# A change to a kernel

A Trainium2 kernel in Tile. Each change is traced through the code before it is run; then its result is given, and at the end why.

## The inputs

From the reference program:

~~~python
kernel_name = 'mk_metaformer_d2_conv_nchw128_0a6681'
~~~

The reference program's inputs, by name, type and shape:

~~~text
x: float32 [2, 128, 64, 64]
L0_conv_b1_offw: float32 [2, 128, 1, 1]
L0_conv_b1_offb: float32 [2]
L0_conv_b1_modw: float32 [1, 128, 1, 1]
L0_conv_b1_modb: float32 [1]
L0_conv_b1_regw: float32 [256, 128, 1, 1]
L0_conv_b1_gng: float32 [256]
L0_conv_b1_gnb: float32 [256]
L0_conv_b2_offw: float32 [2, 128, 1, 1]
L0_conv_b2_offb: float32 [2]
L0_conv_b2_modw: float32 [1, 128, 1, 1]
L0_conv_b2_modb: float32 [1]
L0_conv_b2_regw: float32 [256, 128, 1, 1]
L0_conv_b2_gng: float32 [256]
L0_conv_b2_gnb: float32 [256]
L0_conv_b3_offw: float32 [18, 128, 3, 3]
L0_conv_b3_offb: float32 [18]
L0_conv_b3_modw: float32 [9, 128, 3, 3]
L0_conv_b3_modb: float32 [9]
L0_conv_b3_regw: float32 [256, 128, 3, 3]
L0_conv_b3_gng: float32 [256]
L0_conv_b3_gnb: float32 [256]
L0_conv_b4_offw: float32 [98, 128, 7, 7]
L0_conv_b4_offb: float32 [98]
L0_conv_b4_modw: float32 [49, 128, 7, 7]
L0_conv_b4_modb: float32 [49]
L0_conv_b4_regw: float32 [256, 128, 7, 7]
L0_conv_b4_gng: float32 [256]
L0_conv_b4_gnb: float32 [256]
L0_conv_pool_w: float32 [256, 128, 1, 1]
L0_conv_pool_gng: float32 [256]
L0_conv_pool_gnb: float32 [256]
L0_conv_fuse_w: float32 [128, 1280, 1, 1]
L0_conv_fuse_gng: float32 [128]
L0_conv_fuse_gnb: float32 [128]
L0_ffn_router_w: float32 [128, 8]
L0_ffn_router_b: float32 [8]
L0_ffn_expert_w: float32 [8, 128, 128]
L0_ffn_expert_b: float32 [8, 128]
L1_conv_in_proj_w: float32 [512, 128]
L1_conv_dwconv_w: float32 [512, 1, 5, 5]
L1_conv_conv1d_w: float32 [256, 1, 4]
L1_conv_conv1d_b: float32 [256]
L1_conv_x_proj_w: float32 [40, 256]
L1_conv_dt_proj_w: float32 [256, 8]
L1_conv_dt_proj_b: float32 [256]
L1_conv_A_log: float32 [256, 16]
L1_conv_D: float32 [256]
L1_conv_out_proj_w: float32 [128, 256]
L1_conv_ca_fc1_w: float32 [16, 256]
L1_conv_ca_fc2_w: float32 [256, 16]
L1_conv_sa_conv_w: float32 [1, 2, 7]
L1_ffn_gate_w: float32 [64, 128]
L1_ffn_gate_b: float32 [64]
L1_ffn_weight1: float32 [64, 129, 512]
L1_ffn_weight2: float32 [64, 513, 128]
~~~

## The kernel

This version passes the check below. Parts that the changes do not touch are left out, as marked.

~~~python
import functools
from collections import deque
from contextlib import ExitStack
from itertools import chain
import concourse.bass as bass
import concourse.tile as tile
from concourse import mybir
from concourse._compat import with_exitstack
F32 = mybir.dt.float32
I32 = mybir.dt.int32
AF = mybir.ActivationFunctionType
ALU = mybir.AluOpType
AX = mybir.AxisListType
PSUM = bass.MemoryType.PSUM
ET = mybir.EngineType
DRAM = bass.MemoryType.DRAM
P = 128
B = 2
C = 128
H = W = 64
N = H * W
NT = N // P
GT = 4
OT = 2
CH = 10
HT = 30
NG = NT // GT
BRANCH = [(1, 0), (1, 0), (3, 1), (7, 3)]
TAPS = [(j, ky, kx, p) for j, (k, p) in enumerate(BRANCH) for ky in range(k) for kx in range(k)]
NTAP = len(TAPS)
FIRST = [0, 1, 2, 11]
# ... lines 32 to 36 left out
HID = 512
DS = 16
LC = 512
# ... lines 40 to 49 left out
class Env:
    def __init__(self, tc, ctx, d):
        self.tc, self.nc, self.d = tc, tc.nc, d
        cp = ctx.enter_context(tc.tile_pool(name="const", bufs=1))
        nc = self.nc
        self.ident = cp.tile([P, P], F32, name="ident")
        nc.sync.dma_start(out=self.ident, in_=d["c_ident"])
        self.gm16 = cp.tile([P, P], F32, name="gm16")
        nc.scalar.dma_start(out=self.gm16, in_=d["c_gm16"])
        self.gm8 = cp.tile([P, P], F32, name="gm8")
        nc.scalar.dma_start(out=self.gm8, in_=d["c_gm8"])
        self.zero = cp.tile([P, 512], F32, name="zero")
        nc.vector.memset(self.zero, 0.0)
# ... lines 63 to 68 left out
def token_norm_gen(env, pool, tag, src, dst, eps):
# ... lines 70 to 73 left out
    for j in range(GT):
        nc.vector.bn_stats(st[:, j, :], src[:, j, :])
        nc.vector.bn_aggr(mv[:, j, :], st[:, j, :])
    yield from rstd_gen(nc, rs, mv[:, :, 1], eps)
    for j in range(GT):
        nc.vector.tensor_scalar(
            dst[:, j, :], src[:, j, :], mv[:, j, 0:1], rs[:, j : j + 1], ALU.subtract, ALU.mult
        )
    yield
def token_norm(*args):
    for _ in token_norm_gen(*args):
        pass
def transpose4(nc, ident, ps, srcs):
    for j, s in enumerate(srcs):
        nc.tensor.transpose(ps[:, j, :], s, ident)
def group_coefs_gen(env, pool, pp, mv, gamma, beta, gm, k, eps, tag):
    nc = env.nc
    new = lambda t: pool.tile([P, k], F32, name=f"{tag}_{t}", tag=f"{tag}_{t}")
    m, v, mg, d, sc, sh = (new(t) for t in ("m", "v", "mg", "d", "sc", "sh"))
    ps = pp.tile([P, 2, k], F32, name=tag + "_ps", tag="m")
    nc.vector.tensor_copy(m, mv[:, :, 0])
    nc.tensor.matmul(ps[:, 0, :], gm, m, start=True, stop=True)
    for _ in range(4):
        yield
    nc.vector.tensor_copy(mg, ps[:, 0, :])
    nc.vector.tensor_tensor(d, m, mg, ALU.subtract)
    nc.vector.tensor_tensor(d, d, d, ALU.mult)
    nc.vector.tensor_tensor(d, d, mv[:, :, 1], ALU.add)
    nc.tensor.matmul(ps[:, 1, :], gm, d, start=True, stop=True)
    for _ in range(4):
        yield
    nc.vector.tensor_copy(v, ps[:, 1, :])
    yield from rstd_gen(nc, v, v, eps)
    yield
    nc.vector.tensor_tensor(sc, v, gamma, ALU.mult)
# ... lines 109 to 126 stand in the diff
def mixed(gens, n):
    todo, live = deque(gens), deque()
    while todo or live:
        if todo and len(live) < n:
# ... lines 131 to 139 stand in the diff
    for _ in mixed(gens, n):
        pass
class L0Conv:
    def __init__(self, env, ctx, x1):
        tc, nc, d = env.tc, env.nc, env.d
        self.env, self.x1 = env, x1
        pool = lambda name, bufs, **kw: ctx.enter_context(tc.tile_pool(name=name, bufs=bufs, **kw))
        wp = pool("l0w", 1)
        self.dp = pool("l0d", 1, space=DRAM)
        self.gn = wp.tile([P, 2, 10], F32, name="gn")
        self.gnf = wp.tile([P, 2], F32, name="gnf")
        self.stats = [wp.tile([P, 8, NG, 6], F32, name=f"stats{b}") for b in range(B)]
        self.xm = [wp.tile([P, 1], F32, name=f"xm{b}") for b in range(B)]
        self.table = [self.dp.tile([TW * TW, 4 * C], F32, name=f"table{b}", tag=f"table{b}") for b in range(B)]
        self.yd = [self.dp.tile([8, P, N], F32, name=f"yd{b}", tag=f"yd{b}") for b in range(B)]
        self.xp = [self.dp.tile([P, H + 6, W + 6], F32, name=f"xp{b}", tag=f"xp{b}") for b in range(B)]
        self.fd = [self.dp.tile([P, N], F32, name=f"fd{b}", tag=f"fd{b}") for b in range(B)]
        dram = lambda name, shape, dt: self.dp.tile(shape, dt, name=name, tag=name)
        self.w4d = {(1, g): dram(f"w4d{g}", [P, GT, NTAP, 4], F32) for g in range(NG)}
        self.idxd = {(1, g): dram(f"idxd{g}", [P, GT, NTAP], I32) for g in range(NG)}
        self.normed = set()
    def open_offsets(self, pool):
# ... lines 162 to 166 left out
        self.base = wp.tile([P, OT, 2 * NTAP], F32, name="base")
        self.ring = wp.tile([P, 7, RS + 1, W], F32, name="ring")
        self.padc = [wp.tile([P, 8, W + 6], F32, name=f"padc{i}") for i in range(2)]
        self.xsum = wp.tile([P, NG], F32, name="xsum")
        self.sp = pool("l0n", 1)
# ... lines 172 to 183 left out
        self.env.nc.sync.dma_start(out=self.regw[c], in_=self.env.d["regw"][:, c * CH : (c + 1) * CH, :])
# ... lines 185 to 199 left out
    def norm(self, b, pp, tag):
        yield from self.zero_table(b)
        yield from mixed([self.norm_group(b, g, self.sp, pp, tag, slack=2) for g in range(NG)], 2)
        yield from self.norm_end(b)
    def norm_group(self, b, g, sp, pp, tag, xc=None, slack=0):
        env, nc = self.env, self.env.nc
# ... lines 206 to 212 left out
        pt = pp.tile([P, GT, P], F32, name="nrm_pt", tag=tag)
# ... lines 214 to 216 left out
        for _ in range(2 + slack):
# ... lines 218 to 221 left out
        at = self.padc[g % 2][:, :, 3 : 3 + W]
# ... lines 223 to 233 left out
        for _ in range(2 + slack):
# ... lines 235 to 244 left out
    def offset_stream(self, runs, ahead=None):
        nc = self.env.nc
        arith = iter(())
        todo = deque()
        def piece():
            nonlocal arith
            if todo:
                wait, what = todo[0]
                if wait:
                    todo[0] = wait - 1, what
# ... lines 255 to 263 left out
        for b, g, dst in runs:
            while not (ahead or b in self.normed):
                yield from piece()
            idx, w4 = dst or self.new_group(self.op)
# ... lines 268 to 294 left out
            ahead = None
        while todo:
            yield from piece()
        for _ in arith:
# ... lines 299 to 301 left out
        self.env.nc.sync.dma_start(out=stage[:, :n, :], in_=self.xp[b][:, y0 : y0 + n, :])
# ... lines 303 to 309 left out
    def products(self, r0):
# ... lines 311 to 317 left out
        todo = [mm(nc.tensor.matmul, po, win(3, 3), self.wcen, start=True, stop=False)]
# ... lines 319 to 324 left out
    def corners(self, t0, raw, idx, w4, store):
        nc, sp = self.env.nc, self.op
        yxm = sp.tile([P, 3, OT, NTAP], F32, name="yxm")
        for i, (k, _) in enumerate(BRANCH):
# ... lines 329 to 346 left out
        up = sp.tile([P, n], F32, name="up")
# ... lines 348 to 373 left out
        if store:
            b, g, idx, w4 = store
# ... lines 376 to 378 left out
    def new_group(self, pool):
        w4 = pool.tile([P, GT, NTAP, 4], F32, name="w4")
        idx = pool.tile([P, GT, NTAP], I32, name="idx")
        return idx, w4
    def load_group(self, b, g):
        nc = self.env.nc
        idx, w4 = self.new_group(self.ip)
# ... lines 386 to 388 left out
    def run(self, build, after):
        env, tc, nc = self.env, self.env.tc, self.env.nc
        pools = lambda ctx: lambda name, bufs, **kw: ctx.enter_context(tc.tile_pool(name=name, bufs=bufs, **kw))
        with ExitStack() as ctx:
# ... lines 393 to 398 left out
            first = ctx.enter_context(ExitStack())
# ... lines 400 to 403 left out
            right = lambda name: pools(psum)(name, 1, space=PSUM, side="right")
            self.p_f = deque([right("l0po")])
            cur = self.new_group(self.ip)
            with (
                tc.tile_pool(name="nrm", bufs=3) as sp,
                tc.tile_pool(name="nrmp", bufs=4, space=PSUM) as pp,
            ):
                xs = []
                for g in range(NG):
                    if g % GT == 0:
                        x = self.vp.tile([P, GT, 4 * C], F32, name="v")
                    xs.append(x[:, g % GT, :])
                    nc.sync.dma_start(out=xs[g], in_=env.d["x"][0, :, g * 512 : (g + 1) * 512])
                self.load_weights()
                for _ in self.zero_table(0):
                    pass
# ... lines 420 to 423 left out
                others = Side()
                others.add(mixed(norms[2:], 3))
                for _ in range(24):
                    others.step()
                offsets = self.offset_stream([(0, 0, cur)], stage)
                while others.todo:
                    next(offsets)
                    for _ in range(3):
                        others.step()
                self.load_chunk(0)
                for _ in self.norm_end(0):
                    pass
                for _ in offsets:
                    pass
# ... lines 438 to 441 left out
            self.pending = [(n, functools.partial(self.load_chunk, c)) for n, c in ((1, 1), (10, 2), (30, 5))]
            early = psum.enter_context(ExitStack())
            p_m = pools(early)("l0pm", 1, space=PSUM, side="right")
            def more():
# ... lines 446 to 452 stand in the diff
            def runs():
                for g in range(1, NG):
                    ahead[g] = self.new_group(self.ip)
                    yield 0, g, ahead[g]
                    yield 1, g - 1, None
                yield 1, NG - 1, None
            conv.add(self.offset_stream(runs()))
            for g in range(NG):
                self.sample(0, g, *cur, conv, rest, 2 if g else 3)
                cur = ahead.get(g + 1)
            conv.drain()
            rest.drain()
            psum.close()
            first.close()
            side = ctx.enter_context(tc.tile_pool(name="l0ps", bufs=2, space=PSUM))
            rest.add(after(0, side))
# ... lines 469 to 475 stand in the diff
            for _, f in self.pending:
# ... lines 477 to 483 stand in the diff
            for j in tiles:
                nc.gpsimd.indirect_dma_start(
                    out=v[:, j, :],
                    out_offset=None,
# ... lines 488 to 493 stand in the diff
                if tw == 0:
                    pw = self.p_w.tile([P, GT, HT, 4], F32, name="pw")
                    nc.vector.tensor_copy(pw, w4[:, :, t : t + HT, :])
                if b == 0 and g == 0 and t == 0:
# ... lines 498 to 504 stand in the diff
                    v = self.vp.tile([P, GT, 4 * C], F32, name="v")
# ... lines 506 to 530 stand in the diff
                if len(self.late) > 2:
                    self.late.popleft()()
                due = [f for n, f in self.pending if n == 0]
                self.pending = [(n - 1, f) for n, f in self.pending if n]
# ... lines 535 to 542 stand in the diff
        first, last = t == FIRST[br], t == FIRST[br] + BRANCH[br][0] ** 2 - 1
        if first:
            self.out = [self.p_o.tile([P, 512], F32, name="out") for _ in range(2)]
        for half in range(2):
            nc.tensor.matmul(
# ... lines 548 to 550 left out
                start=first,
# ... lines 552 to 554 left out
        if t % CH == CH - 1 and c in (0, 1, 3, 4) and not (b == B - 1 and g == NG - 1 and c > 2):
            self.pending.append((4, functools.partial(self.load_chunk, c + 3 if c < 3 else c - 3)))
        if last:
            for half in range(2):
                r = 2 * br + half
                ys = self.stp.tile([P, 512], F32, name="ys", bufs=4)
                nc.scalar.copy(ys, self.out[half])
                nc.scalar.dma_start(out=self.yd[b][r, :, g * 512 : (g + 1) * 512], in_=ys)
                self.pending.append((4, functools.partial(nc.vector.bn_stats, self.stats[b][:, r, g, :], ys)))
    def finish(self, b, fp, sp, pp, cs):
        env, nc, d = self.env, self.env.nc, self.env.d
        x1, stats, xm = self.x1[b], self.stats[b], self.xm[b]
        ps = lambda shape, name: pp.tile(shape, F32, name=name, tag="m")
        fw = fp.tile([P, 10, C], F32, name="fw")
        pw = fp.tile([P, 256], F32, name="pwl")
        nc.sync.dma_start(out=fw, in_=d["fuse_w"])
        nc.sync.dma_start(out=pw, in_=d["pool_w"])
        mv = fp.tile([P, 10, 2], F32, name="mv")
        while self.made[b] < NG * NTAP or self.pending:
            yield
        for i in range(8):
            nc.vector.bn_aggr(mv[:, i, :], stats[:, i, :, :])
# ... lines 577 to 579 left out
        px = ps([P, 2], "px")
        for half in range(2):
            nc.tensor.matmul(px[:, half : half + 1], pw[:, half * P : (half + 1) * P], xm, start=True, stop=True)
# ... lines 583 to 585 left out
        sc, sh = yield from coefs
        x5 = fp.tile([P, 2], F32, name="x5")
        nc.vector.tensor_tensor(x5, mv[:, 8:10, 0], sc[:, 8:10], ALU.mult)
# ... lines 589 to 591 left out
        pf = ps([P, 1], "pf")
# ... lines 593 to 599 left out
        def fetch(g):
            if g < nk:
                ycs[g] = sp.tile([P, 8, cs], F32, name="yc", bufs=2)
                cut = slice(g * cs, (g + 1) * cs)
# ... lines 604 to 606 left out
        for _ in range(3):
            yield
        held = deque()
        for g in range(nk):
            cut = slice(g * cs, (g + 1) * cs)
            yc = ycs.pop(g)
            fetch(g + 1)
            po = ps([P, cs], "pfo")
            for i in range(10):
                if i >= 2:
                    nc.tensor.matmul(po, fw[:, i - 2, :], yc[:, i - 2, :], start=i == 2, stop=i == 9)
                if i < 8:
                    nc.scalar.activation(
# ... lines 620 to 626 stand in the diff
            nc.scalar.activation(fa[:, :cs], po, AF.Identity, bias=fv)
            nc.scalar.dma_start(out=self.fd[b][:, cut], in_=fa[:, :cs])
            held.append(functools.partial(nc.vector.bn_stats, fst[:, g, :], fa[:, :cs]))
        for _ in range(2):
# ... lines 631 to 636 left out
        sc, sh = yield from coefs
        def residual(g):
            cut = slice(g * 512, (g + 1) * 512)
# ... lines 640 to 645 left out
            nc.scalar.activation(fa, fa, AF.Relu, bias=sh, scale=sc)
# ... lines 647 to 649 left out
            nc.sync.dma_start(out=x1[:, cut], in_=xc)
            yield
        yield from mixed([residual(g) for g in range(NG)], 2)
class L0Ffn:
    def __init__(self, env, dp, wp, gp):
        nc, d = env.nc, env.d
        self.env, self.dp, self.gp = env, dp, gp
        self.rw = wp.tile([P, E0], F32, name="rw")
        self.rb = wp.tile([P, E0], F32, name="rb")
        self.ew = wp.tile([P, E0 * C], F32, name="ew")
        self.eb = wp.tile([E0, C], F32, name="eb")
        self.tri = wp.tile([P, E0, E0], F32, name="tri")
        nc.sync.dma_start(out=self.rw, in_=d["router_w"])
        nc.sync.dma_start(out=self.rb, in_=d["router_b"].partition_broadcast(P))
        nc.sync.dma_start(out=self.ew, in_=d["expert_w"])
        nc.sync.dma_start(out=self.eb, in_=d["expert_b"].rearrange("o (e c) -> (o e) c", c=C))
        nc.sync.dma_start(out=self.tri, in_=d["c_tri"].partition_broadcast(P))
    def group(self, b, g, x1, x2, sp, pp):
        env, nc = self.env, self.env.nc
        bank = lambda shape, name: pp.tile(shape, F32, name=name, tag="m")
# ... lines 670 to 675 left out
        pt = bank([P, GT, P], "pt")
        transpose4(nc, env.ident, pt, [xc[:, j, :] for j in range(GT)])
        nc.scalar.copy(xt, pt)
        for _ in range(2 + more):
# ... lines 680 to 690 left out
        for _ in range(2 + more):
# ... lines 692 to 697 left out
        nc.vector.tensor_tensor(lg, lg, s1.unsqueeze(2).to_broadcast([P, GT, E0]), ALU.subtract)
# ... lines 699 to 703 left out
        nc.vector.tensor_tensor(lg, lg, s1.unsqueeze(2).to_broadcast([P, GT, E0]), ALU.mult)
        mine = lg.unsqueeze(3).to_broadcast(big)
        other = lg.unsqueeze(2).to_broadcast(big)
# ... lines 707 to 711 left out
        nc.vector.tensor_tensor(eq, eq, self.tri.unsqueeze(1).to_broadcast(big), ALU.mult)
# ... lines 713 to 717 left out
        nc.vector.scalar_tensor_tensor(gate, rank, 1.5, lg, ALU.is_lt, ALU.mult)
        nc.vector.tensor_reduce(s1, gate, AX.X, ALU.add)
        nc.vector.reciprocal(s1, s1)
        nc.vector.tensor_tensor(gate, gate, s1.unsqueeze(2).to_broadcast([P, GT, E0]), ALU.mult)
        yield
        pg = bank([E0, GT, P], "pg")
        for j in range(GT):
            nc.tensor.transpose(pg[:, j, :], gate[:, j, :], env.ident)
        gtr = sp.tile([E0, GT, P], F32, name="gtr")
        nc.scalar.copy(gtr, pg)
        gd = self.dp.tile([E0, 512], F32, name=f"gd{b}_{g}", tag=f"gd{b}_{g}")
        nc.scalar.dma_start(out=gd, in_=gtr.rearrange("e j t -> e (j t)"))
# ... lines 730 to 736 stand in the diff
            nc.gpsimd.tensor_tensor(gb[:, h:, :], gb[:, h:, :], flat.to_broadcast([P, E0 - h, 512]), ALU.mult)
        for e in range(0, h, 2):
            nc.vector.tensor_tensor(
                gb[:, e : e + 2, :], gb[:, e : e + 2, :], flat.to_broadcast([P, 2, 512]), ALU.mult
            )
            yield
        po = bank([P, GT, C], "po")
        for j in range(GT):
            cut = slice(j * P, (j + 1) * P)
# ... lines 746 to 752 left out
        for _ in range(1 + 2 * more):
            yield
        nc.vector.tensor_tensor(xt, xt, po, ALU.add)
        nc.sync.dma_start(out=x2[:, g * GT : (g + 1) * GT, :], in_=xt)
        yield
PH, PW = 8, 6
KP = (PH + 4) * (PW + 4)
NI, NJ = H // PH, (W + PW - 1) // PW
# ... lines 761 to 767 stand in the diff
def view(ap, offset, dims):
    return bass.AP(ap.tensor, ap.offset + offset, [list(ap.ap[0])] + [list(x) for x in dims])
def position_matrices(env, pos):
    nc, w = env.nc, env.d["dwconv_w"]
    n = KP * NPOS * CG
    flat = pos.rearrange("o p s c -> o p (s c)")
    for o in range(512 // CG):
        for at in range(0, NPOS * CG, 512):
            nc.sync.dma_start(out=flat[o, :, at : at + 512], in_=env.zero[:KP, :512])
            if at % 1024:
                yield
    for t in range(25):
        dy, dx = divmod(t, 5)
        for o in range(512 // CG):
# ... lines 782 to 786 left out
            src = w[t : t + 1, o * CG : (o + 1) * CG].unsqueeze(1).to_broadcast([1, PW, CG])
            nc.sync.dma_start(out=to, in_=src.to_broadcast([PH, PW, CG]))
            yield
class L1Conv:
    def __init__(self, env, dp, wp, x2, x3):
        nc, d = env.nc, env.d
        self.env, self.dp, self.x2, self.x3 = env, dp, x2, x3
        self.pos = dp.tile([512 // CG, KP, NPOS, CG], F32, name="pos")
        self.wp = wp
    def constants(self):
        nc, d, wp = self.env.nc, self.env.d, self.wp
        def load(name, shape, src=None):
            t = wp.tile(shape, F32, name="w_" + name)
            nc.sync.dma_start(out=t, in_=d[name] if src is None else src)
# ... lines 801 to 805 left out
        self.A = load("A_log", [P, 2, DS])
# ... lines 807 to 812 left out
        for i, (_, t, _) in enumerate(SQUARES):
            nc.vector.memset(self.sqb[:, i : i + 1], t)
        nc.scalar.activation(self.A, self.A, AF.Exp)
        nc.vector.tensor_scalar(self.A, self.A, -1.0, None, ALU.mult)
# ... lines 817 to 828 left out
    def convs(self, b, sp, pp):
        env, nc, d = self.env, self.env.nc, self.env.d
        bank = lambda shape, name: pp.tile(shape, F32, name=name, tag="m")
        held = deque()
        def later(*todo):
            held.append(todo)
            if len(held) > 2:
                for f in held.popleft():
                    f()
        def last():
# ... lines 839 to 845 stand in the diff
        nc.sync.dma_start(out=ipw, in_=d["in_proj_w"])
        hs = sp.tile([P, NJ, H + 4, PW + 4], F32, name="hs", bufs=1)
        for j in range(NJ):
            nc.vector.memset(hs[:, j, :, :], 0.0)
# ... lines 850 to 856 stand in the diff
            ch = o * CG % yg
            if ch == 0:
                Y = sp.tile([NPATCH, NPOS, yg], F32, name="Y", bufs=1)
# ... lines 860 to 862 left out
            own = ipw[:, o * CG : (o + 1) * CG]
            for p0 in range(0, NPATCH, 8):
                ps = bank([KP, 8, CG], "ps1")
                for k in range(8):
                    i, j = divmod(p0 + k, NJ)
# ... lines 868 to 874 stand in the diff
                for c in range(8):
                    nc.tensor.matmul(
# ... lines 877 to 883 stand in the diff
            x_half = o < 4
            for py in range(PH):
                img = sp.tile([yg, NI, W], F32, name="img", tag="io", bufs=3)
                at = (o + 1) * CG % 256 or 256
                ch = slice(at - yg, at)
                dst = self.xsd[b][ch, 3:] if x_half else self.zsd[b][ch, :]
                dst = dst.rearrange("c (i y x) -> c y i x", y=PH, x=W)[:, py, :, :]
                for x0, nx in ((0, 4), (4, 2)):
                    ps = bank([yg, nx, NPATCH], "ps3")
                    for x in range(nx):
                        nc.tensor.transpose(ps[:, x, :], Y[:, py * PW + x0 + x, :], env.ident[:NPATCH, :NPATCH])
                    nj = NJ if x0 + nx <= W - PW * (NJ - 1) else NJ - 1
                    to = view(img, x0, [(W, NI), (PW, nj), (1, nx)])
                    todo = [copy(to, ps.rearrange("p x (i j) -> p i j x", j=NJ)[:, :, 0:nj, :])]
                    if x0:
# ... lines 899 to 905 stand in the diff
                yield
                nc.vector.tensor_reduce(zst[:, 1, (o - 4) * CG // yg, :], Y, AX.X, ALU.max)
            yield
        yield from mixed([self.position_attention(b, zst, sp, bank), self.channel_attention(b, sp, bank)], 2)
    def norm(self, b, g, hs, sp, bank):
        env, nc = self.env, self.env.nc
        hn = sp.tile([P, GT, C], F32, name="hn", tag="io", bufs=3)
        nc.sync.dma_start(out=hn, in_=self.x2[b][:, g * GT : (g + 1) * GT, :])
        yield
        yield
        yield from token_norm_gen(env, sp, "n2", hn, hn, 1e-6)
        pb = bank([P, GT, P], "pb")
        transpose4(nc, env.ident, pb, [hn[:, j, :] for j in range(GT)])
        yield
        yield
        pb = pb.rearrange("p j (y x) -> p (j y) x", x=W)
        rows = slice(2 + 8 * g, 10 + 8 * g)
        nc.scalar.copy(
            hs[:, 1:NJ, rows, 0:PW].rearrange("p j y x -> p y j x"),
            pb[:, :, 4:W].rearrange("p y (j x) -> p y j x", x=PW),
        )
        nc.scalar.copy(hs[:, 0, rows, 2:PW], pb[:, :, 0:4])
        nc.scalar.copy(hs[:, 0 : NJ - 1, rows, PW : PW + 4], hs[:, 1:NJ, rows, 0:4])
        yield
# ... lines 930 to 933 left out
        for _ in range(3):
# ... lines 935 to 938 left out
    def channel_attention(self, b, sp, bank):
        nc = self.env.nc
        st = sp.tile([P, 2, 2, NG], F32, name="st8", bufs=1)
        yield from mixed([self.channel_stats(b, h, g, st, sp) for h in range(2) for g in range(NG)], 2)
# ... lines 943 to 949 left out
        p1 = bank([16, 2], "p1")
# ... lines 951 to 954 left out
        nc.vector.tensor_tensor(r2, r1, p1, ALU.mult)
        yield
        p2 = bank([P, 2, 2], "p2")
# ... lines 958 to 962 left out
        nc.vector.tensor_tensor(self.w1[b], self.c1w, ca.unsqueeze(2).to_broadcast([P, 2, 4]), ALU.mult)
        yield
    def position_attention(self, b, zst, sp, bank):
        nc = self.env.nc
        zz = sp.tile([NPATCH, 2, NPOS], F32, name="zz", bufs=1)
        for s, op in enumerate((ALU.add, ALU.max)):
            nc.vector.tensor_reduce(zz[:, s, :], zst[:, s, :, :].rearrange("p o s -> p s o"), AX.X, op)
        nc.vector.tensor_scalar(zz[:, 0, :], zz[:, 0, :], 1.0 / 256, None, ALU.mult)
# ... lines 971 to 973 left out
        for s in range(2):
            img = att[s, 3 : 3 + N].rearrange("(i y x) -> i y x", y=PH, x=W)
            for i in range(NI):
                src = zz[NJ * i : NJ * (i + 1), s, :].rearrange("p (y x) -> p y x", x=PW)
                nc.sync.dma_start(
                    out=img[i, :, 0 : W - last].rearrange("y (j x) -> j y x", x=PW), in_=src[0 : NJ - 1, :, :]
                )
                nc.sync.dma_start(out=img[i, :, W - last :].unsqueeze(0), in_=src[NJ - 1 : NJ, :, 0:last])
# ... lines 982 to 988 stand in the diff
        sh = sp.tile([14, 512], F32, name="sh14", tag="io", bufs=3)
        for s in range(2):
            nc.sync.dma_start(
# ... lines 992 to 996 left out
        pa = bank([1, 512], "pa")
# ... lines 998 to 1002 left out
    def prepare(self, b, k, sp, pp, res):
        env, nc = self.env, self.env.nc
        l0 = k * LC
        bank = lambda shape, name: pp.tile(shape, F32, name=name, tag="m")
        wk = lambda name: sp.tile([P, 2, LC], F32, name=name, tag="wk", bufs=5)
        xc = sp.tile([P, 2, LC + 3], F32, name="xc", bufs=1)
        nc.sync.dma_start(
            out=xc, in_=self.xsd[b].rearrange("(h p) l -> p h l", p=P)[:, :, l0 : l0 + LC + 3]
# ... lines 1011 to 1015 left out
        zz = sp.tile([P, 2, LC], F32, name="zc")
        nc.sync.dma_start(out=zz, in_=self.zsd[b].rearrange("(h p) l -> p h l", p=P)[:, :, l0 : l0 + LC])
        sa = sp.tile([P, LC], F32, name="sab", bufs=1)
        nc.sync.dma_start(out=sa, in_=self.sad[b][0, l0 : l0 + LC].partition_broadcast(P))
        halves = range(2)
        xs = sp.tile([P, 2, LC], F32, name="xs", bufs=1)
# ... lines 1022 to 1057 left out
        res.update(bc=bc)
# ... lines 1059 to 1061 left out
        for h in halves:
            pd.append(bank([P, LC], "pd"))
            nc.tensor.matmul(pd[h], self.dtw[:, h * P : (h + 1) * P], xd[0:8, :], start=True, stop=True)
            nc.gpsimd.tensor_tensor(zz[:, h, :], zz[:, h, :], s2[:, h, :], ALU.mult)
# ... lines 1066 to 1073 left out
        nc.vector.tensor_scalar(q, e, LINEAR[0], LINEAR[1], ALU.mult, ALU.add)
        yield
        nc.vector.tensor_tensor(q, q, e, ALU.mult)
        ts = []
        for i, (sc, _, add) in enumerate(SQUARES):
            ts.append(wk("t"))
            nc.scalar.activation(ts[i], e, AF.Square, bias=self.sqb[:, i : i + 1], scale=sc)
            yield
            if i:
                nc.vector.scalar_tensor_tensor(q, ts[i - 1], SQUARES[i - 1][2], q, ALU.add, ALU.mult)
        yield
        nc.vector.scalar_tensor_tensor(q, ts[-1], SQUARES[-1][2], q, ALU.add, ALU.mult)
        dl = sp.tile([P, 2, LC], F32, name="delta")
        yield
        nc.vector.scalar_tensor_tensor(dl, v, 0.0, q, ALU.max, ALU.add)
        yield from gap(2)
        du = sp.tile([P, 2, LC], F32, name="du")
        for h in halves:
# ... lines 1092 to 1118 stand in the diff
                k, n, half = units[u]
                das[u] = ps.tile([P, LC], F32, name="da", bufs=3)
                dl = pieces[k]["dl"][:, half, :]
                nc.scalar.activation(das[u], dl, AF.Exp, scale=self.A[:, half, n : n + 1])
        def fetch(i):
            for i in range(len(bcb), i + 1):
# ... lines 1125 to 1131 stand in the diff
            if first:
# ... lines 1133 to 1145 stand in the diff
                side.todo.appendleft(project(k - 1))
            last = n == DS - 2 and half == 0
            if last and k == NK - 1:
                rest.drain()
            if k + 1 < B * NK and k + 1 not in pieces and (k != NK - 1 or not rest.todo):
                gen, pieces[k + 1] = nxt(k + 1)
                side.add(gen)
            fetch(i + BCB - 2)
            if k >= NK and u % 24 == 12:
                ahead()
            bc = bcb[i]
            s = das.pop(u)
            nc.vector.tensor_tensor_scan(s, s, dbs.pop(u), state[:, half, n : n + 1], ALU.mult, ALU.add)
            if last:
                side.drain()
                fetch(i + BCB - 2)
            drive(u + AHEAD)
# ... lines 1163 to 1169 stand in the diff
                adds.extend((u + 3, k, h, dg[:, h, :], now["xs"][:, h, :], True, False) for h in range(2))
            adds.append((u + 2, k, half, env.ident, sc, False, n == DS - 1))
            while adds and adds[0][0] <= u:
# ... lines 1173 to 1181 stand in the diff
            pass
    def project(self, b, k, py, ys, sp, pp):
        nc = self.env.nc
        xr = sp.tile([P, GT, C], F32, name="xr", bufs=1)
        nc.sync.dma_start(out=xr, in_=self.x2[b][:, k * GT : (k + 1) * GT, :])
        for half in range(2):
            y = ys[:, half, :]
            nc.vector.tensor_tensor(y, y, py[half], ALU.mult)
            yield
        yield
        po = pp.tile([P, GT, P], F32, name="po", tag="m")
        for j in range(GT):
            for half in range(2):
                nc.tensor.matmul(
                    po[:, j, :],
                    ys[:, half, j * P : (j + 1) * P],
                    self.ow[:, half, :],
                    start=half == 0,
                    stop=half == 1,
                )
        yield
        yield
        yield
# ... lines 1205 to 1224 stand in the diff
EARLY = 9
LATE = 4
class L1Ffn:
    def __init__(self, env, ctx):
        self.env, self.ctx = env, ctx
        self.early, self.w1 = None, []
    def fetch(self, pool):
        c = len(self.w1)
        w1 = pool.tile([P, EC, HID], F32, name="wt")
        src = self.env.d["weight1"][c * EC : (c + 1) * EC, 0:C, :].rearrange("e p h -> p e h")
        self.env.nc.sync.dma_start(out=w1, in_=src)
# ... lines 1236 to 1242 stand in the diff
        tc, nc, d = self.env.tc, self.env.nc, self.env.d
        env = self.env
        with ExitStack() as ctx:
            wp = ctx.enter_context(tc.tile_pool(name="f1w", bufs=1))
            late = ctx.enter_context(tc.tile_pool(name="f1y", bufs=LATE))
# ... lines 1248 to 1252 left out
            pq = ctx.enter_context(tc.tile_pool(name="f1q", bufs=1, space=PSUM))
            pd = pq.tile([P, P], F32, name="pd")
            self.gate(x3, G, s1, pd, late)
            hp = ctx.enter_context(tc.tile_pool(name="f1h", bufs=1))
            ob = [hp.tile([P, P], F32, name=f"ob{b}") for b in range(B)]
            ip = ctx.enter_context(tc.tile_pool(name="f1i", bufs=6))
            x3t = {}
            work = [(b, g) for b in range(B) for g in range(NG)]
            def load(i):
                if i < len(work):
                    b, g = work[i]
# ... lines 1264 to 1266 left out
            with (
                tc.tile_pool(name="f1o", bufs=3) as sp,
                tc.tile_pool(name="f1op", bufs=4, space=PSUM) as pp,
            ):
                for i, (b, g) in enumerate(work):
                    load(i + 5)
                    x = x3t.pop(i)
# ... lines 1274 to 1283 left out
    def gate(self, x3, G, s1, pd, late):
        env, tc, nc, d = self.env, self.env.tc, self.env.nc, self.env.d
        with (
            tc.tile_pool(name="f1r", bufs=1) as rp,
            tc.tile_pool(name="f1s", bufs=2) as sp,
            tc.tile_pool(name="f1p", bufs=2, space=PSUM) as pp,
        ):
# ... lines 1291 to 1332 left out
            pw = pp.tile([P, B, C], F32, name="pw", bufs=1)
            for g in range(NG):
# ... lines 1335 to 1337 left out
                pt = pp.tile([P, GT, P], F32, name="pgt", tag="pb")
# ... lines 1339 to 1351 left out
            for b in range(B):
                own = slice(b * E1, (b + 1) * E1)
                nc.vector.tensor_copy(rows[own, :], pw[own, b, :])
            nc.tensor.transpose(pd, rows, env.ident)
    def experts(self, hp, pd, ob, w2b, late, then):
        env, tc, nc, d = self.env, self.env.tc, self.env.nc, self.env.d
        K = E1 // EQ
        R = P // EQ
        own = hp.tile([P, E1, P], F32, name="own")
# ... lines 1361 to 1378 left out
        with (
            tc.tile_pool(name="f1b", bufs=2) as bp,
            tc.tile_pool(name="f1hp", bufs=2, space=PSUM) as pp,
            tc.tile_pool(name="f1op1", bufs=1, space=PSUM) as po,
        ):
# ... lines 1384 to 1391 left out
            for q in range(K):
# ... lines 1393 to 1398 left out
                hs = bp.tile([P, HID], F32, name="hs")
                nc.vector.tensor_tensor(hs, ph, w1b[:, q, :], ALU.add)
                nc.scalar.activation(hs, hs, AF.Gelu)
                pt = pp.tile([P, NHC, P], F32, name="pt")
# ... lines 1403 to 1410 left out
            for q in range(K):
                ph = pp.tile([P, NHC, C], F32, name="ph")
                for e in range(EQ):
                    w = w2[(q * EQ + e) // EC]
                    nc.tensor.matmul(
                        ph.rearrange("p h o -> p (h o)"),
                        own[:, q * EQ + e, :],
# ... lines 1418 to 1427 left out
            for b in range(B):
                nc.vector.memset(ob[b], 0.0)
                mine = slice(b * E1, (b + 1) * E1)
                nc.vector.tensor_tensor(ob[b][mine, :], pa[mine, :], w2b[mine, :], ALU.add)
@with_exitstack
def metaformer_kernel(ctx: ExitStack, tc: tile.TileContext, d: dict, out: bass.AP):
    env = Env(tc, ctx, d)
    dp = ctx.enter_context(tc.tile_pool(name="x", bufs=1, space=DRAM))
    tile_d = lambda shape, name: [dp.tile(shape, F32, name=f"{name}{b}", tag=f"{name}{b}") for b in range(B)]
    x1 = tile_d([P, N], "x1_")
    x2, x3 = tile_d([P, NT, C], "x2_"), tile_d([P, NT, C], "x3_")
    keep = ctx.enter_context(tc.tile_pool(name="keep", bufs=1))
    last = L1Ffn(env, ctx)
    with tc.manual_schedule(engines={ET.PE, ET.DVE, ET.Activation, ET.Pool, ET.SP}), ExitStack() as l0:
        mixer = L1Conv(env, dp, keep, x2, x3)
        def after(b, pp):
# ... lines 1444 to 1454 stand in the diff
    last.run(x3, out)
def _layout(i):
    import numpy as np
# ... lines 1458 to 1460 left out
    for j, (k, _) in enumerate(BRANCH):
        ow, ob = a[f"L0_conv_b{j + 1}_offw"], a[f"L0_conv_b{j + 1}_offb"]
        w = np.concatenate([ow[0::2], ow[1::2], a[f"L0_conv_b{j + 1}_modw"]], 0)
        wmat.append(w.transpose(1, 2, 3, 0))
        bias += [ob[0::2], ob[1::2], a[f"L0_conv_b{j + 1}_modb"]]
    w1, w2, w3, w4 = wmat
    d["wcen"] = np.concatenate([w1[:, 0, 0], w2[:, 0, 0], w3[:, 1, 1], w4[:, 3, 3]], 1)
    d["wring"] = np.stack([np.concatenate([w3[:, y - 2, x - 2], w4[:, y, x]], 1) for y, x in RING], 1)
    d["wout"] = np.stack([w4[:, y, x] for y, x in OUTER], 1)
# ... lines 1470 to 1506 left out
        same = part[:, None] // n == part[None, :] // n
        d[f"c_gm{n}"] = same.astype(np.float32) / n
    base = np.empty((P, OT, 2, NTAP), np.float32)
    for t, (_, ky, kx, pad) in enumerate(TAPS):
# ... lines 1511 to 1531 left out
~~~

## The check

Each version is built for the chip and then run in the instruction-level simulator with its race detector on. The run must end, and the outputs must be finite and agree with the reference within bounds. A version can fail by a data race, a semaphore race, a deadlock, NaN or inf, wrong values, a read of memory that it has not written, or a refusal by the build. The simulator fills memory that was never written with NaN and refuses most reads of bytes that still belong to an earlier tile. Tile gives a tile its slot at its first write; tiles of one tag take their slots in the order in which the code first writes them, while other ready work may be reordered; a deadlock over slots is found when the kernel is built.

## Change 1, to the kernel above

~~~diff
--- before.py
+++ after.py
@@ -109,18 +109,36 @@
     nc.vector.tensor_tensor(d, mg, sc, ALU.mult)
     nc.vector.tensor_tensor(sh, beta, d, ALU.subtract)
     return sc, sh
+WEIGHT = {
+    None: (0.22, 0.11),
+    "fuse": (0.68, 0.38),
+    "expert": (0.3, 0.11),
+    "gates": (0.3, 0.2),
+    "norm": (0.42, 0.11),
+    "patch": (1.15, 0.65),
+    "place": (0.9, 0.45),
+    "image": (0.6, 0.45),
+    "wait": (0.3, 0.3),
+    "prepare": (0.5, 0.5),
+}
+def of(kind, gen):
+    for k in gen:
+        yield k or kind
 class Side:
-    def __init__(self):
-        self.todo = deque()
+    def __init__(self, beside=0):
+        self.todo, self.beside, self.credit = deque(), beside, 0
+    def work(self):
+        self.credit += 1
+        while self.credit > 0 and self.todo:
+            self.credit -= WEIGHT[self.step()][self.beside]
     def add(self, *gens):
         self.todo.extend(gens)
     def step(self):
         while self.todo:
             try:
-                return next(self.todo[0]) or SMALL
+                return next(self.todo[0])
             except StopIteration:
                 self.todo.popleft()
-        return 0.0
     def drain(self):
         while self.todo:
             self.step()
@@ -131,9 +149,9 @@
             live.append(todo.popleft())
         gen = live.popleft()
         try:
-            weight = next(gen)
+            kind = next(gen)
             live.append(gen)
-            yield weight
+            yield kind
         except StopIteration:
             pass
 def together(gens, n):
@@ -446,7 +464,7 @@
                 early.close()
                 self.p_f.append(right("l0po2"))
                 yield
-            conv, rest = Side(), Side()
+            conv, rest = Side(), Side(0)
             self.late, self.made = deque(), [0, 0]
             rest.add(self.norm(1, p_m, "misc"), more(), build)
             ahead = {}
@@ -469,7 +487,7 @@
             cur = self.load_group(1, 0)
             for g in range(NG):
                 nxt = self.load_group(1, g + 1) if g + 1 < NG else None
-                self.sample(1, g, *cur, conv, rest, 2)
+                self.sample(1, g, *cur, conv, rest)
                 cur = nxt
             for f in self.late:
                 f()
@@ -477,7 +495,7 @@
                 f()
             self.pending = []
             rest.drain()
-    def sample(self, b, g, idx, w4, conv, rest, pace):
+    def sample(self, b, g, idx, w4, conv, rest, pace=None):
         env, nc = self.env, self.env.nc
         pw, vs = None, {}
         def gather(v, t, tiles):
@@ -488,6 +506,17 @@
                     in_=self.table[b],
                     in_offset=bass.IndirectOffsetOnAxis(ap=idx[:, j, t : t + 1], axis=0),
                 )
+        def begin(t):
+            if t < NTAP:
+                v = vs[t] = self.vp.tile([P, GT, 4 * C], F32, name="v")
+                gather(v, t, range(GT))
+                for j in range(2):
+                    for q in range(2):
+                        corner = v[:, j, q * C : (q + 1) * C]
+                        nc.scalar.mul(corner, corner, w4[:, j, t, q : q + 1])
+        order = (2, 0) if b else (0, 2)
+        if b:
+            begin(0)
         for br, (k, _) in enumerate(BRANCH):
             for t in range(FIRST[br], FIRST[br] + k * k):
                 tw = t % HT
@@ -498,7 +527,10 @@
                     for i in range(6):
                         vs[i] = self.vp.tile([P, GT, 4 * C], F32, name="v")
                         gather(vs[i], i, range(0, 2))
-                if t in vs:
+                if b:
+                    begin(t + 1)
+                    v = vs.pop(t)
+                elif t in vs:
                     v = vs.pop(t)
                     gather(v, t, range(2, GT))
                 else:
@@ -506,25 +538,26 @@
                     gather(v, t, range(GT))
                 v4 = v.rearrange("p j (q c) -> p j q c", q=4)
                 up = v4[:, :, 0:2, :]
-                w = pw[:, :, tw, 0:2].unsqueeze(3).to_broadcast([P, GT, 2, C])
-                nc.vector.tensor_tensor(up, up, w, ALU.mult)
-                for j in range(0, GT, 2):
+                own = slice(2 if b else 0, GT)
+                w = pw[:, own, tw, 0:2].unsqueeze(3).to_broadcast([P, GT - own.start, 2, C])
+                nc.vector.tensor_tensor(up[:, own], up[:, own], w, ALU.mult)
+                for j in order:
                     two = slice(j, j + 2)
                     low = self.p_r.tile([P, 2, 2, C], F32, name="low")
                     w = pw[:, two, tw, 2:4].unsqueeze(3).to_broadcast([P, 2, 2, C])
                     nc.vector.tensor_tensor(low, v4[:, two, 2:4, :], w, ALU.mult)
                     nc.vector.tensor_tensor(up[:, two], up[:, two], low, ALU.add)
                 pt = self.p_t.tile([P, GT, P], F32, name="pst")
-                for j in range(GT):
-                    for q in range(2):
-                        nc.tensor.matmul(
-                            pt[:, j, :],
-                            v4[:, j, q, :],
-                            env.ident,
-                            is_transpose=True,
-                            start=j == 0 and q == 0,
-                            stop=j == GT - 1 and q == 1,
-                        )
+                adds = [(i + j, q) for i in order for j in range(2) for q in range(2)]
+                for at in adds:
+                    nc.tensor.matmul(
+                        pt[:, at[0], :],
+                        v4[:, at[0], at[1], :],
+                        env.ident,
+                        is_transpose=True,
+                        start=at == adds[0],
+                        stop=at == adds[-1],
+                    )
                 st = self.stp.tile([P, 512], F32, name="st", bufs=3)
                 nc.scalar.copy(st, pt.rearrange("p j t -> p (j t)"))
                 self.late.append(functools.partial(self.product, b, g, br, t, st))
@@ -535,8 +568,11 @@
                 for f in due:
                     f()
                 conv.step()
-                for _ in range(pace):
-                    rest.step()
+                if pace is None:
+                    rest.work()
+                else:
+                    for _ in range(pace):
+                        rest.step()
     def product(self, b, g, br, t, st):
         nc = self.env.nc
         self.made[b] += 1
@@ -620,7 +656,7 @@
                         yc[:, i, :], yc[:, i, :], AF.Relu, bias=sh[:, i : i + 1], scale=sc[:, i : i + 1]
                     )
                 if i % 2:
-                    yield 0.38
+                    yield "fuse"
                 if i == 7 and len(held) > 1:
                     held.popleft()()
             fa = sp.tile([P, 512], F32, name="fa", bufs=3)
@@ -730,7 +766,7 @@
         gb = sp.tile([P, E0, 512], F32, name="gb")
         nc.sync.dma_start(out=gb, in_=gd.partition_broadcast(P))
         for _ in range(3 + 4 * more):
-            yield 0.2
+            yield "gates"
         flat = xnt.rearrange("p j t -> p (j t)").unsqueeze(1)
         h = E0 - self.gp
         if self.gp:
@@ -761,7 +797,6 @@
 NPATCH = NI * NJ
 NPOS = PH * PW
 CG = 64
-SMALL = 0.11
 TB = 1
 AHEAD = 3
 BCB = 5
@@ -839,7 +874,7 @@
             while held:
                 for f in held.popleft():
                     f()
-                yield 0.3
+                yield "wait"
             yield
         copy = lambda out, in_: functools.partial(nc.scalar.copy, out, in_)
         ipw = sp.tile([P, 512], F32, name="ipw", bufs=1)
@@ -850,7 +885,7 @@
             if j % 4 == 3:
                 yield
         yield
-        yield from mixed([self.norm(b, g, hs, sp, bank) for g in range(NG)], 2)
+        yield from of("norm", mixed([self.norm(b, g, hs, sp, bank) for g in range(NG)], 2))
         yg = CG if b == 0 else 2 * CG
         zst = sp.tile([NPATCH, 2, 256 // yg, NPOS], F32, name="zst", bufs=1)
         for o in range(512 // CG):
@@ -868,7 +903,7 @@
                     patch = hs[:, j, PH * i : PH * i + PH + 4, :].rearrange("p y x -> p (y x)")
                     nc.tensor.matmul(ps[:, k, :], patch, own, start=True, stop=True)
                 later(copy(X[:, :, p0 : p0 + 8], ps.rearrange("p k c -> p c k")))
-                yield 0.65
+                yield "patch"
             yield from last()
             for c0 in range(0, CG, 8):
                 ps = bank([NPATCH, 8, NPOS], "ps2")
@@ -877,7 +912,7 @@
                         ps[:, c, :], X[:, c0 + c, :], tm[:, :, c0 + c], start=True, stop=True
                     )
                 later(copy(Y[:, :, ch + c0 : ch + c0 + 8], ps.rearrange("p c s -> p s c")))
-                yield 0.45
+                yield "place"
             yield from last()
             if ch + CG < yg:
                 continue
@@ -899,7 +934,7 @@
                         todo.append(functools.partial(nc.sync.dma_start, out=dst, in_=img))
                     later(*todo)
                     if x0 or b == B - 1:
-                        yield 0.45
+                        yield "image"
             yield from last()
             if not x_half:
                 nc.vector.tensor_reduce(zst[:, 0, (o - 4) * CG // yg, :], Y, AX.X, ALU.add)
@@ -982,7 +1017,7 @@
                 if i % 2:
                     yield
         for _ in range(6):
-            yield 0.25
+            yield "wait"
         yield from mixed([self.position_weights(b, g, sp, bank) for g in range(NG)], 3)
     def position_weights(self, b, g, sp, bank):
         nc, att = self.env.nc, self.att[b]
@@ -1092,27 +1127,24 @@
             nc.gpsimd.tensor_tensor(du[:, h, :], dl[:, h, :], xs[:, h, :], ALU.mult)
             yield
         res.update(xs=xs, zz=zz, dl=dl, du=du)
-    def scan(self, sp, ps, pp, rest, ahead):
+    def scan(self, sp, up, ps, pp, rest, ahead):
         env, nc = self.env, self.env.nc
-        states = [sp.tile([P, 2, DS], F32, name=f"state{b}", bufs=1) for b in range(B)]
+        states = [up.tile([P, 2, DS], F32, name=f"state{b}", bufs=1) for b in range(B)]
         for state in states:
             nc.vector.memset(state, 0.0)
-        dg = sp.tile([P, 2, P], F32, name="dg", bufs=1)
+        dg = up.tile([P, 2, P], F32, name="dg", bufs=1)
         for h in range(2):
             nc.vector.tensor_scalar(dg[:, h, :], env.ident, self.D[:, h : h + 1], None, ALU.mult)
         NK = N // LC
         def nxt(k):
             res = {}
             return self.prepare(k // NK, k % NK, sp, pp, res), res
-        gen, res = nxt(0)
-        for _ in gen:
-            pass
         units = [(k, n, half) for k in range(B * NK) for n in range(DS) for half in range(2)]
-        pieces, das, dbs, bcb = {0: res}, {}, {}, {}
+        pieces, das, dbs, bcb = {0: self.first}, {}, {}, {}
         def drive(u):
             if u < len(units):
                 k, n, half = units[u]
-                dbs[u] = sp.tile([P, LC], F32, name="db", bufs=AHEAD + 1)
+                dbs[u] = up.tile([P, LC], F32, name="db", bufs=AHEAD + 1)
                 nc.gpsimd.tensor_tensor(dbs[u], pieces[k]["du"][:, half, :], bcb[u // 2][:, 0, :], ALU.mult)
         def decay(u):
             if u < len(units):
@@ -1125,7 +1157,7 @@
                 k, n = divmod(i, DS)
                 if "bc" not in pieces.get(k, {}):
                     break
-                bcb[i] = sp.tile([P, 2, LC], F32, name="bcb", bufs=BCB)
+                bcb[i] = up.tile([P, 2, LC], F32, name="bcb", bufs=BCB)
                 nc.sync.dma_start(out=bcb[i], in_=pieces[k]["bc"][n].partition_broadcast(P))
         adds, py = deque(), {}
         def add(k, half, by, what, first, last):
@@ -1133,13 +1165,13 @@
                 py[k, half] = ps.tile([P, LC], F32, name=f"py{half}", tag=f"py{half}", bufs=1)
             nc.tensor.matmul(py[k, half], by, what, start=first, stop=last)
         def project(k):
-            return self.project(k // NK, k % NK, [py.pop((k, h)) for h in range(2)], pieces[k]["zz"], sp, pp)
+            return self.project(k // NK, k % NK, [py.pop((k, h)) for h in range(2)], pieces[k]["zz"], up, pp)
         fetch(BCB - 3)
         for u in range(AHEAD):
             drive(u)
         decay(0)
         decay(1)
-        side, keep, credit = Side(), None, 0
+        side, keep = Side(), None
         for u, (k, n, half) in enumerate(units):
             now, i, state = pieces[k], u // 2, states[k // NK]
             if k and n == 1 and half == 0:
@@ -1163,7 +1195,7 @@
             if keep:
                 nc.scalar.copy(*keep)
             decay(u + 2)
-            sc = sp.tile([P, LC], F32, name="sc", bufs=6)
+            sc = up.tile([P, LC], F32, name="sc", bufs=6)
             nc.vector.tensor_tensor(sc, s, bc[:, 1, :], ALU.mult)
             keep = state[:, half, n : n + 1], s[:, LC - 1 : LC]
             if n == 0 and half == 0:
@@ -1173,9 +1205,7 @@
                 add(*adds.popleft()[1:])
             for _ in range(2 if rest.todo or k != NK - 1 else 4):
                 side.step()
-            credit += 1
-            while credit > 0 and rest.todo:
-                credit -= rest.step()
+            rest.work()
         while adds:
             add(*adds.popleft()[1:])
         for _ in project(B * NK - 1):
@@ -1205,20 +1235,26 @@
         nc.vector.tensor_tensor(xr, xr, po, ALU.add)
         nc.sync.dma_start(out=self.x3[b][:, k * GT : (k + 1) * GT, :], in_=xr)
         yield
+    def begin(self, pp):
+        nc, d = self.env.nc, self.env.d
+        self.open, self.first = ExitStack(), {}
+        sp = self.sp = self.open.enter_context(self.env.tc.tile_pool(name="scs", bufs=2, side="right"))
+        self.dtw = sp.tile([8, 256], F32, name="dtw", bufs=1)
+        self.ow = sp.tile([P, 2, P], F32, name="ow", bufs=1)
+        nc.sync.dma_start(out=self.dtw, in_=d["dt_proj_w"])
+        nc.sync.dma_start(out=self.ow, in_=d["out_proj_w"])
+        yield from of("prepare", self.prepare(0, 0, sp, pp, self.first))
     def run(self, after, ahead):
         tc = self.env.tc
         with (
-            tc.tile_pool(name="scs", bufs=2) as sp,
+            self.open,
+            tc.tile_pool(name="scu", bufs=2, side="right") as up,
             tc.tile_pool(name="scp", bufs=2, space=PSUM) as ps,
             tc.tile_pool(name="scm", bufs=3, space=PSUM) as pp,
         ):
-            self.dtw = sp.tile([8, 256], F32, name="dtw", bufs=1)
-            self.ow = sp.tile([P, 2, P], F32, name="ow", bufs=1)
-            self.env.nc.sync.dma_start(out=self.dtw, in_=self.env.d["dt_proj_w"])
-            self.env.nc.sync.dma_start(out=self.ow, in_=self.env.d["out_proj_w"])
-            rest = Side()
+            rest = Side(1)
             rest.add(after(pp))
-            self.scan(sp, ps, pp, rest, ahead)
+            self.scan(self.sp, up, ps, pp, rest, ahead)
 EC = 4
 EQ = 16
 NHC = HID // P
@@ -1236,7 +1272,7 @@
         self.w1.append(w1)
     def ahead(self):
         if self.early is None:
-            self.early = self.ctx.enter_context(self.env.tc.tile_pool(name="f1x", bufs=EARLY, side="right"))
+            self.early = self.ctx.enter_context(self.env.tc.tile_pool(name="f1x", bufs=EARLY))
         if len(self.w1) < EARLY:
             self.fetch(self.early)
     def run(self, x3, out):
@@ -1444,11 +1480,15 @@
             first = b == 0
             with tc.tile_pool(name=f"fin{b}", bufs=1) as sp:
                 yield from conv.finish(b, sp, sp, pp, 256)
+            if not first:
+                l0.close()
             with tc.tile_pool(name=f"f0w{b}", bufs=1) as wp, tc.tile_pool(name=f"f0s{b}", bufs=2) as sp:
                 ffn = L0Ffn(env, dp, wp, 0 if first else E0 // 2)
-                yield from mixed([ffn.group(b, g, x1[b], x2[b], sp, pp) for g in range(NG)], 2)
+                yield from of("expert", mixed([ffn.group(b, g, x1[b], x2[b], sp, pp) for g in range(NG)], 2))
             with tc.tile_pool(name=f"cv{b}", bufs=2) as sp:
                 yield from mixer.convs(b, sp, pp)
+            if first:
+                yield from mixer.begin(pp)
         conv = L0Conv(env, l0, x1)
         conv.run(chain(mixer.constants(), position_matrices(env, mixer.pos)), after)
         mixer.run(functools.partial(after, 1), last.ahead)
~~~

### Trace

1. The hunks, in order.
 - Hunk 1: adds `WEIGHT` and `of`. `Side` gets `beside`, `credit` and `work()`. `step` returns a kind or None.
 - Hunk 2: `mixed` passes the kind on.
 - Hunk 3: `rest = Side(0)`, psum code unchanged.
 - Hunks 4 and 5: batch 1 calls `sample` with no pace.
 - Hunks 6 to 8: `begin(t)` adds a one-tap-ahead tile `v` (pool `self.vp`, [P,4,512] F32, 8 KiB), with four ScalarE multiplies from `w4`. The vector product shrinks to j 2..3, and `order` and `adds` reorder `low` and the transposes into `pt`.
 - Hunk 9: `work()` or paced steps.
 - Yield hunks: numbers become kind strings, and `SMALL` goes.
 - Scan hunks: `state`, `dg`, `db`, `bcb`, `sc` and `xr` move to pool `scu`. Piece 0 comes from `self.first`.
 - `begin`/`run` of L1Conv: pool `scs` opens early, on the right side.
 - `f1x` moves to the left side.
 - `after`: `l0.close()` for b=1, `mixer.begin(pp)` for b=0.

2. `WEIGHT[self.step()]`: can a key be missing? The printed kinds are fuse, gates, wait, norm, patch, place, image, expert and prepare, and all are in the dict. A bare yield gives None, which is a key. `step()` on an emptied deque also falls through to None. Numbers in printed lines are all replaced. A numeric yield or a use of `SMALL` in a left-out line cannot be checked.

3. Does `work()` terminate? Each trip subtracts at least 0.11, so credit 1 takes at most about 10 steps. While `finish(0)` waits on `self.made[b] < NG * NTAP or self.pending`, its yields are None (0.22), about five trips per tap, and then sampling continues. Late products from batch 0 are popped by the first taps of batch 1, so `made[0]` reaches 480. The final `rest.drain()` comes after `self.pending = []`. No endless loop.

4. `of` drops a generator's return value. It wraps `mixed(...)` and `prepare(...)`, neither of whose results is used. The coefficient generators still use `yield from` directly.

5. Taps for b=1. `begin(0)` sets `vs[0]`. At t=0 `begin(1)` runs, then `vs.pop(0)`. At t=30 `begin(31)` runs, `pop(30)` follows, and tw=0 rebuilds `pw`. At t=59 `begin(60)` does nothing since NTAP = 1+1+9+49 = 60, and `pop(59)` takes the last. FIRST = 0, 1, 2, 11 makes t contiguous, so each pop finds its key and none is left over.

6. Are all upper corners scaled exactly once? ScalarE covers j 0,1 and q 0,1 with `w4[:, j, t, q : q + 1]`, a [P,1] scale. VectorE covers `own = slice(2, 4)`, with w shaped [P, 2, 2, C] against `up[:, own]` of [P, 2, 2, C]. For b=0, own is 0..4 and the shape is [P,4,2,C], as before. Lower corners are multiplied through `low` for both j pairs. Every corner is scaled once, by weights of its own t.

7. Who orders ScalarE against the gather and VectorE? The gather writes `v[:, j, :]` from the Pool queue, the multiply reads the same tile, and the vector add on `up[:, 0:2]` reads the multiply's bytes. All go through a tile whose accesses are tracked, and Tile emits the semaphores. `w4` comes from `load_group`, issued before the matching `sample`. The Trainium skill (ScalarE) gives scale as an immediate or a [128,1] pointer, so the operand is legal.

8. Slots of `vp`. The look-ahead needs two live tiles, `v[t]` and `v[t+1]`. Batch 0 writes six at once at t=0 before popping any, with none of their transposes yet emitted, so under in-order issue the pool must hold at least six. The older tile in each slot has all its readers earlier in program order. Could ScalarE block on gather t+1 while the gather needs ScalarE? The gather's slot was used by tap t-5 or earlier, whose transposes depend only on multiplies already ahead in the queue. No cycle.

9. The transposes. `adds` for b=1 is (2,0),(2,1),(3,0),(3,1),(0,0)...(1,1). Start is on (2,0) only. `pt` is 4*128*4 = 2048 bytes, one bank. By the Trainium skill (PSUM), the first flag clears the bank's bits. Later q=0 writes then find clear bits and overwrite, and q=1 adds. That holds for pair 2 first as well. The stop is on (1,1). For b=0 the order is the old one.

10. Pool stacks. `begin` opens `scs` on the right while `conv.run`'s pools are open, and those close first. If they lie on the left, the two stacks are separate. The printed SBUF pools of the conv have no side, and the printed right-side ones, `l0po`, `l0po2` and `l0pm`, are PSUM. The SBUF pools of left-out lines 393 to 403 cannot be seen. In `run`, `self.open` is entered first and exits last, after `scu`: right-side order holds.

11. `f1x` on the left: is anything opened below it that closes earlier? `l0` used to stay open until the scan ended. Now `l0.close()` runs in `after(1)` once `fin1` has closed and before `f0w1` opens, so l0w is on top at that point. `rest.drain()` at `last and k == NK - 1` finishes `cv1` before `ahead()` can run at k >= NK. Then `f1x` sits above `keep` and belongs to the outer context, with `f1w` above it closing first. The order closes. After l0 closes, `L0Ffn` and `convs` use x1, x2, dp and mixer tiles, not conv's.

12. Does early `prepare(0, 0)` find its data? `begin` loads `dtw` and `ow` before it. `convs(0)` has emitted the writes of xsd, zsd and sad. `constants()` was in `rest`, drained before `after(0)` was added. `res` is filled as `self.first`, which `scan` takes as `pieces[0]`. Its SBUF tiles live in `scs`, which stays open across the conv's exit.

13. PSUM slots for it: `l0ps` has bufs=2 where `scm` had 3. The printed peak is `pd[0]` and `pd[1]`, two banks. The matmul into them reads `xd`, an SBUF copy, so the projection bank can be released earlier. The other chains of `after(0)` are over. Two suffice for the printed lines; left-out lines 1022 to 1057 might hold one longer.

14. Space. `scs` at the end of `after(0)` includes xc 4120, wk 5*4096, zc 8192, sab 2048, xs 4096, delta 8192, du 8192 and dtw+ow 2048: about 56 KiB plus left-out tags. `cv0` has closed by then; its printed `hs` alone is 11*68*10*4 = 29920 bytes, beside X, Y, tm and ipw. The total cannot be formed. For the scan phase, scs+scu equals the old scs, and l0w is gone under f1x.

15. Names in `scan`: `states`, `dg`, `dbs`, `bcb`, `sc` and the project call all use `up`, a parameter. `nxt` still uses `sp`. `credit` is gone along with its reads. Buffer counts per tag are unchanged: db AHEAD+1, bcb 5, sc 6, xr 1.

16. Weighing. Nothing printed fails. The riskiest access is ScalarE's in-place scaling of the prefetched tile, closed by the tap count in step 5 and the coverage in step 6. What remains open is space or a third bank in the early prepare, neither shown by a printed line. The forecast is a pass.

Verdict before the run: it passes the check (chance of passing: 80 in 100).

### Result

The version deadlocked.

~~~text
DeadlockException: Deadlock detected!
Tile yc_23149 (needed by I-23150, InstDMACopy from kernel.py::640) is waiting for a slot of tag 'yc' (without tag= or offset=, a tile's tag is its name) of pool 'fin0' (bufs=2); all of that tag's slots are held by yc_22969, yc_23008.
Tile ys_22652 (needed by I-22653, InstTensorCopy from kernel.py::597) is waiting for a slot of tag 'ys' (without tag= or offset=, a tile's tag is its name) of pool 'l0s' (bufs=4); all of that tag's slots are held by ys_22562, ys_22565, ys_22607, ys_22610.
Tile out_22693 (needed by I-22695, InstMatmult from kernel.py::583) is waiting for a slot of tag 'out' (without tag= or offset=, a tile's tag is its name) of pool 'l0py' (bufs=2); all of that tag's slots are held by out_22648, out_22649.
Tile v_22919 (needed by I-22922, InstDMACopy from kernel.py::503) is waiting for a slot of tag 'v' (without tag= or offset=, a tile's tag is its name) of pool 'l0v' (bufs=6); all of that tag's slots are held by v_22658, v_22697, v_22736, v_22775, v_22836, v_22878.
If the tiles on a line above must be live at the same time, raise bufs= for their tag or give some of them another tag.
  line 1568, in kernel: with _tile.TileContext(nc) as tc:
~~~

## Trying a fix

`ys_22652` needs a slot of `ys` (`bufs=4`), held by `ys_22562`, `ys_22565`, `ys_22607`, `ys_22610`. Taps 59, 0 and 1 each end a branch; their products come in taps 1, 2 and 3 of the next group, so tap 3 claims a fifth `ys`. The first pair's `bn_stats`, queued with count 4, comes only at the end of tap 5. VectorE's tap 5 first needs the ScalarE multiplies that `begin(t + 1)` puts in at tap 4, behind the blocked `ys` copy. `begin` closes this cycle. `out_22693` (`out` held by `out_22648`, `out_22649`), `v_22919` (six holders) and `yc_23149` (held by `yc_22969`, `yc_23008`) wait downstream. Each slot's last read must be emitted before its next claim. Count 1 does that; `bufs=6` costs 4 KiB, and count 3 leaves side work able to close the cycle.

~~~diff
--- before.py
+++ after.py
@@ -597,5 +597,5 @@
                 nc.scalar.copy(ys, self.out[half])
                 nc.scalar.dma_start(out=self.yd[b][r, :, g * 512 : (g + 1) * 512], in_=ys)
-                self.pending.append((4, functools.partial(nc.vector.bn_stats, self.stats[b][:, r, g, :], ys)))
+                self.pending.append((1, functools.partial(nc.vector.bn_stats, self.stats[b][:, r, g, :], ys)))
     def finish(self, b, fp, sp, pp, cs):
         env, nc, d = self.env, self.env.nc, self.env.d
~~~

With count 1 the first pair's `bn_stats` comes at the end of tap 2, before tap 3 claims the third pair, and it waits only on copies and matmuls emitted earlier. The `st`, `out` and printed `fa` slots already keep that order. No memory is added. `finish` may start a few taps sooner. Hidden behind the deadlock may remain a wait for the two PSUM banks of the early `prepare`; a pass is likelier than not. Chance of passing: 75 in 100.

The patched version passed the check.

The run confirms that emitting the `bn_stats` one tap later instead of four removes the deadlock, and that the feared space and bank faults do not stop the build; it was not run on a chip. The patch cures the fault for the check and gives up three taps of postponement. "must be emitted before its next claim" is too strong: count 4 broke that order and passed before the change. That count 3 fails was not tested.

## Why change 1 failed

The rule is that of slots under in-order issue: a claim may stand ahead of the read that frees its slot only while nothing in front of that read waits for work behind the claim. The message gives the slot wait; the order comes from the code.

Before the change the claim already stood ahead of the `bn_stats`, but a tap's vector work read no ScalarE scaling, so VectorE could run ahead and free the slot.

On a chip. The build stops while the instructions are being ordered, so no program exists and nothing reaches a chip.

The trace in hindsight. Step 8 went wrong. It asked "Could ScalarE block on gather t+1 while the gather needs ScalarE?" and closed with "No cycle", having tested only the `v` slots. The same queue also carries `nc.scalar.copy(ys, self.out[half])`, whose slots wait for a postponed reader.

Step 7 named the new order from ScalarE to VectorE but did not ask what stands ahead of the scaling on ScalarE. No step traced `ys` or the count 4, although `FIRST`, `BRANCH`, `bufs=4` and the count were all printed.

Step 16 then said "Nothing printed fails", which is false, since the lines that make the cycle are printed. It left space and a third PSUM bank as the open risks, and missed this one. The patched version passed with both left as they were.

To carry over. When a change makes one engine's per-tap work depend on another engine, list every slot wait already ahead of the new instruction on that engine, and count in which tap the postponed reader that frees the slot is issued. Then ask whether anything in front of that reader now waits for work behind the slot wait. Do this above all where claims come close together, as here at group boundaries, where several branches end in consecutive taps.
